# A change to a kernel

A Trainium2 kernel in Tile for eight cores. Each change is traced through the code before it is run; then its result is given, and at the end why.

## The inputs

From the reference program:

~~~python
kernel_name = 'mk_macaron_d1_jaxref_r2_50e679'
~~~

The reference program's inputs, by name, type and shape, before any split over the cores:

~~~text
L0_attn_x: bfloat16 [4, 4096, 512]
L0_attn_qkv_w: bfloat16 [1536, 512]
L0_attn_qkv_b: bfloat16 [1536]
L0_attn_rpb: bfloat16 [16, 25]
L0_attn_proj_w: bfloat16 [512, 512]
L0_attn_proj_b: bfloat16 [512]
L0_ffn_weight: bfloat16 [512, 512]
L0_ffn_bias: bfloat16 [512]
~~~

## The kernel

This version passes the check below.

~~~python
import concourse.bass as bass
from concourse import mybir
from concourse.libnrt import PhysicalAddress, get_dma_mask_from_physical, logical_to_physical_core_id
from concourse.masks import make_identity
A = mybir.AluOpType
F32 = mybir.dt.float32
BF = mybir.dt.bfloat16
I16 = mybir.dt.int16
ET = mybir.EngineType
ACT = mybir.ActivationFunctionType
AX = mybir.AxisListType.X
NTOK = 16384
OWN = 2048
HALO = 6
LOC = OWN + 2 * HALO
QH = 52
QP = 2 * QH
NB = 10
KPAD = 2092
QPAD = NB * 2 * QP
SCALE = 32 ** -0.5
EPS = 1e-5
def input_shard_spec():
    return {}
def kernel(tc, ins, outs):
    nc = tc.nc
    xin = ins["L0_attn_x"].rearrange("b l d -> (b l) d")
    wqkv, bqkv = ins["L0_attn_qkv_w"], ins["L0_attn_qkv_b"]
    rpb, wp, bp = ins["L0_attn_rpb"], ins["L0_attn_proj_w"], ins["L0_attn_proj_b"]
    wf, bf = ins["L0_ffn_weight"], ins["L0_ffn_bias"]
    out = outs[0].rearrange("b l d -> (b l) d")
    pid = nc.partition_id()
    import contextlib
    with contextlib.ExitStack() as es:
        ec = es.enter_context
        const = ec(tc.sbuf_pool(name="const", bufs=1))
        big = ec(tc.sbuf_pool(name="big", bufs=1))
        wk = ec(tc.sbuf_pool(name="wk", bufs=2))
        wa = ec(tc.sbuf_pool(name="wa", bufs=3))
        w4 = ec(tc.sbuf_pool(name="w4", bufs=4))
        sm = ec(tc.sbuf_pool(name="sm", bufs=6))
        cp = ec(tc.sbuf_pool(name="cp", bufs=4))
        xld = ec(tc.sbuf_pool(name="xld", bufs=5))
        pmm = ec(tc.psum_pool(name="pmm", bufs=2))
        ptr = ec(tc.psum_pool(name="ptr", bufs=2))
        psS = ec(tc.psum_pool(name="psS", bufs=2))
        pso = ec(tc.psum_pool(name="pso", bufs=2))
        def perm_view(ap):
            return ap.rearrange("p (b j) -> p j b", b=16)
        def jb(ap):
            return ap.rearrange("p (j b) -> p j b", b=16)
        ec(tc.manual_schedule(engines={ET.Pool}))
        gath = nc.dram_tensor("gath", [8, 8, 128, 1024], BF)
        xnT = big.tile([128, 4, KPAD], BF, name="xnT")
        QT = big.tile([128, 4, QPAD], BF, name="QT")
        KT = big.tile([128, 4, KPAD], BF, name="KT")
        aT = QT
        x1 = big.tile([128, 16, 512], BF, name="x1")
        x1h = big.tile([128, 512], BF, name="x1h")
        nc.gpsimd.memset(xnT[:, :, LOC:KPAD], 0.0)
        nc.gpsimd.memset(QT[:, :, OWN:QPAD], 0.0)
        nc.gpsimd.memset(KT[:, :, LOC:KPAD], 0.0)
        wfn = QT[:, :, 512:1024]
        for rt in range(4):
            nc.sync.dma_start(out=wfn[:, rt, :], in_=wf[:, :].rearrange("(b j) i -> j b i", j=32)[8 * rt:8 * rt + 8])
        xcur = {}
        def load_x(g):
            t = xld.tile([128, 2, 512], BF, name="xs")
            nc.sync.dma_start(out=t[:], in_=xin[bass.ds(pid * OWN + 256 * g, 256), :].rearrange("(p t) d -> p t d", t=2))
            xcur[g] = t
        load_x(0)
        xh = big.tile([12, 512], BF, name="xh")
        nc.sync.dma_start(out=xh[0:6, :], in_=xin[bass.ds((pid + 7) % 8 * OWN + (OWN - 6), 6), :])
        nc.sync.dma_start(out=xh[6:12, :], in_=xin[bass.ds((pid + 1) % 8 * OWN, 6), :])
        load_x(1)
        load_x(2)
        wqn = {}
        def load_wq(c):
            wqn[c] = KT[:, :, 512 * c:512 * c + 512]
            nc.scalar.dma_start(out=wqn[c], in_=wqkv[512 * c:512 * c + 512, :].rearrange("(t p) d -> p t d", p=128))
        load_wq(0)
        bq = const.tile([128, 12], BF, name="bq")
        nc.scalar.dma_start(out=bq[:], in_=bqkv[:].rearrange("(t p) -> p t", p=128))
        brq = const.tile([1, 512], BF, name="brq")
        nc.scalar.dma_start(out=brq[:], in_=bqkv[0:512].unsqueeze(0))
        rp = const.tile([16, 25], BF, name="rp")
        nc.scalar.dma_start(out=rp[:], in_=rpb[:, :])
        brow = const.tile([128, 2, 512], BF, name="brow")
        nc.scalar.dma_start(out=brow[:, 0, :], in_=bf[:].unsqueeze(0).broadcast_to([128, 512]))
        nc.scalar.dma_start(out=brow[:, 1, :], in_=bp[:].unsqueeze(0).broadcast_to([128, 512]))
        load_wq(1)
        load_wq(2)
        wpn = QT[:, :, 0:512]
        for rt in range(4):
            nc.sync.dma_start(out=wpn[:, rt, :], in_=wp[:, :].rearrange("(b j) i -> j b i", j=32)[8 * rt:8 * rt + 8])
        ident = const.tile([128, 128], BF, name="ident")
        make_identity(nc, ident[:])
        mhalf = const.tile([128, 1], F32, name="mhalf")
        nc.vector.memset(mhalf[:], -0.5)
        bqf = const.tile([128, 12], F32, name="bqf")
        nc.vector.tensor_copy(bqf[:], bq[:])
        hb = const.tile([128, 512], BF, name="hb")
        NV = 3
        vbuf = []
        for i in range(NV):
            vb = big.tile([128, 16, 33], BF, name=f"vb{i}")
            nc.gpsimd.memset(vb[:, :, 32:33], 1.0)
            vbuf.append(vb)
        NE = 6
        ebuf = []
        en = [0]
        for i in range(NE):
            eb = big.tile([128, 428], BF, name=f"eb{i}")
            nc.gpsimd.memset(eb[:, 416:428], 1.0)
            ebuf.append(eb)
        tmid = big.tile([128, 4, 4, QH], BF, name="tmid")
        tfull = big.tile([128, 4, 4, 6], BF, name="tfull")
        tfirst = big.tile([128, 4, 4, QH], BF, name="tfirst")
        tlast = big.tile([128, 4, 4, QH], BF, name="tlast")
        def tables():
            N = 128
            scr = [nc.dram_tensor(f"scr{k}", [16, 64, N], BF) for k in range(2)]
            er = const.tile([16, 2, N], BF, name="er")
            nc.gpsimd.memset(er[:], 0.0)
            exr = const.tile([16, 25], BF, name="exr")
            nc.scalar.activation(exr[:], rp[:], ACT.Exp)
            rev = const.tile([16, 25], BF, name="rev")
            for idx in range(25):
                nc.gpsimd.tensor_copy(rev[:, 24 - idx:25 - idx], exr[:, idx:idx + 1])
            nc.gpsimd.tensor_copy(er[:, 0, 0:1], rev[:, 18:19])
            nc.gpsimd.tensor_copy(er[:, 0, N - 12:N], rev[:, 6:18])
            nc.gpsimd.tensor_copy(er[:, 1, 0:7], rev[:, 18:25])
            nc.gpsimd.tensor_copy(er[:, 1, N - 18:N], rev[:, 0:18])
            for k in range(2):
                nc.sync.dma_start(out=scr[k][:, :, :], in_=er[:, k, :].unsqueeze(1).broadcast_to([16, 64, N]))
            def toep(s, i0, n, j):
                flat = s[:, :, :].rearrange("h a n -> h (a n)")
                v = flat[:, 0:64 * (N - 1)].rearrange("h (p m) -> p h m", m=N - 1)
                return v[:, :, i0:i0 + n].rearrange("p (r j) m -> p r j m", j=4)[:, :, j, :]
            for j in range(4):
                for half in range(2):
                    nc.sync.dma_start(out=tmid[64 * half:64 * half + 64, j, :, :], in_=toep(scr[0], 0, QH, j))
                    nc.sync.dma_start(out=tfull[64 * half:64 * half + 64, j, :, :], in_=toep(scr[1], 14 * half, 6, j))
            pm = const.tile([128, 1], F32, name="pm")
            nc.gpsimd.memset(pm[:], 1.0)
            def keep(p0, lo, hi):
                nc.gpsimd.affine_select(out=pm[p0:p0 + 64, :], in_=pm[p0:p0 + 64, :], pattern=[[0, 1]], compare_op=A.is_ge,
                                        fill=0.0, base=-lo, channel_multiplier=1)
                nc.gpsimd.affine_select(out=pm[p0:p0 + 64, :], in_=pm[p0:p0 + 64, :], pattern=[[0, 1]], compare_op=A.is_ge,
                                        fill=0.0, base=hi, channel_multiplier=-1)
            keep(0, 6, 18)
            keep(64, 13, 25)
            return pm
        def tables2(pm):
            var = big.tile([128, 2, 16, 6], BF, name="var")
            nc.vector.tensor_scalar(var[:, 0, :, :], tfull[:].rearrange("p j r i -> p (j r) i"), pm[:, 0:1], None, A.mult)
            for half, i0 in ((0, 0), (1, 14)):
                nc.vector.tensor_copy(var[64 * half:64 * half + 64, 1, :, :],
                                      tmid[64 * half:64 * half + 64].rearrange("p j r i -> p (j r) i")[:, :, i0:i0 + 6])
            sel = big.tile([128, 16, 6], BF, name="sel")
            nc.sync.dma_start(out=sel[0:64, :, :], in_=var[0:64, bass.ds(pid % 2, 1), :, :].rearrange("p o c i -> p (o c) i"))
            nc.sync.dma_start(out=sel[64:128, :, :], in_=var[64:128, bass.ds((pid + 1) % 2, 1), :, :].rearrange("p o c i -> p (o c) i"))
            nc.vector.tensor_copy(tfirst[:], tmid[:])
            nc.vector.tensor_copy(tlast[:], tmid[:])
            nc.vector.tensor_copy(tfirst[0:64].rearrange("p j r i -> p (j r) i")[:, :, 0:6], sel[0:64, :, :])
            nc.vector.tensor_copy(tlast[64:128].rearrange("p j r i -> p (j r) i")[:, :, 14:20], sel[64:128, :, :])
        def quant1(y, P, G):
            am = sm.tile([128, 2, 16], F32, name="am")[0:P, 0:G, :]
            nc.vector.tensor_reduce(am, y[0:P, 0:G, :].rearrange("p g (j b) -> p g b j", b=16), AX, A.max, apply_absolute_value=True)
            yield
            a = sm.tile([128, 2, 16], F32, name="a")[0:P, 0:G, :]
            nc.vector.tensor_scalar(a, am, 1.0 / 7.5, 1e-30, A.mult, A.max)
            rf = sm.tile([128, 2, 16], F32, name="rf")[0:P, 0:G, :]
            nc.vector.reciprocal(rf, a)
            d = sm.tile([128, 2, 16], BF, name="d")[0:P, 0:G, :]
            nc.vector.tensor_copy(d, rf)
            yield
            return am, a, d
        def quant2(st, y, am, a, d, P, G, rstd=None, post=1.0, veng=None):
            veng = veng or nc.gpsimd
            v = (w4 if st else wa).tile([128, 2, 512], BF, name=f"v{st}")
            for g in range(G):
                veng.tensor_tensor(jb(v[0:P, g, :]), jb(y[0:P, g, :]), d[:, g, :].unsqueeze(1).broadcast_to([P, 32, 16]), A.mult)
            sb = sm.tile([128, 2, 16], BF, name="sb")
            sbv = sb[0:P, 0:G, :]
            if rstd is not None:
                s = sm.tile([128, 2, 16], F32, name="s")[0:P, 0:G, :]
                nc.gpsimd.tensor_tensor(s, am, rstd[0:P, 0:G].unsqueeze(2).broadcast_to([P, G, 16]), A.mult)
                nc.gpsimd.tensor_scalar(sbv, s, 1e-30, None, A.max)
            else:
                nc.gpsimd.tensor_scalar(sbv, a, post, None, A.mult)
            yield
            vv = v[0:P, 0:G, :]
            Mv = wk.tile([128, 2, 512], BF, name="M")[0:P, 0:G, :]
            nc.vector.tensor_scalar(Mv.bitcast(I16), vv.bitcast(I16), 0x7f80, 0x40, A.bitwise_and, A.bitwise_or)
            nc.vector.tensor_scalar(Mv, Mv, 1.5, 16.0, A.max, A.mult)
            yield
            nc.vector.tensor_tensor(vv, vv, Mv, A.add)
            nc.vector.tensor_tensor(vv, vv, Mv, A.subtract)
            yield
            for g in range(G):
                nc.vector.tensor_tensor(jb(v[0:P, g, :]), jb(v[0:P, g, :]), sbv[:, g, :].unsqueeze(1).broadcast_to([P, 32, 16]), A.mult)
            yield
            return v
        def run(*gens):
            live = [g for g in gens if g is not None]
            while live:
                for g in list(live):
                    try:
                        next(g)
                    except StopIteration:
                        live.remove(g)
        wfT = const.tile([128, 4, 512], BF, name="wfT")
        wqT = const.tile([128, 4, 1536], BF, name="wqT")
        wpT = const.tile([128, 4, 512], BF, name="wpT")
        def prep_wf(g):
            y = wk.tile([128, 2, 512], BF, name="y1")
            for u in range(2):
                nc.scalar.copy(jb(y[:, u, :]), perm_view(wfn[:, 2 * g + u, :]))
            yield
            q = yield from quant1(y, 128, 2)
            wd = yield from quant2(1, y, *q, 128, 2, None, post=0.5, veng=nc.vector)
            for u in range(2):
                ps = ptr.tile([128, 4, 128], BF, name="tr")
                for k in range(4):
                    nc.tensor.transpose(ps[:, k, :], wd[:, u, 128 * k:128 * k + 128], ident[:])
                nc.scalar.copy(wfT[:, :, 128 * (2 * g + u):128 * (2 * g + u) + 128], ps[:])
                yield
        def prep_wq(c):
            for rt in range(4 * c, 4 * c + 4):
                src = wk.tile([128, 512], BF, name="wpm")
                nc.scalar.copy(jb(src[:]), perm_view(wqn[c][:, rt % 4, :]))
                ps = ptr.tile([128, 4, 128], BF, name="tr")
                for k in range(4):
                    nc.tensor.transpose(ps[:, k, :], src[:, 128 * k:128 * k + 128], ident[:])
                nc.scalar.copy(wqT[:, :, 128 * rt:128 * rt + 128], ps[:])
                yield
        bpe = const.tile([128, 512], BF, name="bpe")
        def prep_wp():
            for rt in range(4):
                ps = ptr.tile([128, 4, 128], BF, name="tr")
                for k in range(4):
                    nc.tensor.transpose(ps[:, k, :], wpn[:, rt, 128 * k:128 * k + 128], ident[:])
                nc.scalar.copy(wpT[:, :, 128 * rt:128 * rt + 128], ps[:])
                yield
            bvb = wk.tile([128, 4, 128], BF, name="bvb")
            nc.gpsimd.tensor_copy(bvb[:], bq[:, 8:12].unsqueeze(2).broadcast_to([128, 4, 128]))
            ps = pmm.tile([128, 512], F32, name="mm")
            for k in range(4):
                nc.tensor.matmul(ps[:], lhsT=bvb[:, k, :], rhs=wpT[:, k, :], start=(k == 0), stop=(k == 3))
            nc.vector.tensor_tensor(jb(bpe[:]), jb(ps[:]), perm_view(brow[:, 1, :]), A.add)
            yield
        def rstd_from(vals, P, G, scale, eps):
            with tc.high_priority(offset=400):
                ve = sm.tile([128, 2], F32, name="ve")
                nc.gpsimd.tensor_scalar(ve[0:P, 0:G], vals, scale, eps, A.mult, A.add)
                rs = sm.tile([128, 2], F32, name="rs")
                nc.gpsimd.tensor_tensor(rs[0:P, 0:G], ve[0:P, 0:G], mhalf[0:P, 0:1].broadcast_to([P, G]), A.pow)
            return rs
        Q2 = 7.5 * 7.5
        def ffn_mm(st, xd, P, G):
            ps = ptr.tile([128, 4, 2, 128], BF, name="tr")
            for g in range(G):
                for k in range(4):
                    nc.tensor.transpose(ps[:, k, g, 0:P], xd[0:P, g, 128 * k:128 * k + 128], ident[0:P, 0:P])
            xT = wk.tile([128, 4, 2, 128], BF, name=f"xT{st}")
            with tc.high_priority(offset=300):
                nc.scalar.copy(xT[:, :, 0:G, 0:P], ps[:, :, 0:G, 0:P])
            yield
            for g in range(G):
                po = pmm.tile([128, 512], F32, name="mm")
                for k in range(4):
                    nc.tensor.matmul(po[0:P, :], lhsT=xT[:, k, g, 0:P], rhs=wfT[:, k, :], start=(k == 0), stop=(k == 3))
                yield g, po
        res = {}
        def A1(g):
            halo = g < 0
            P, G = (12, 1) if halo else (128, 2)
            def src(u):
                return xh[:, :] if halo else xcur[g][:, u, :]
            mv = sm.tile([128, 2, 2], F32, name="mv")
            y = wk.tile([128, 2, 512], BF, name="y0")
            nm = sm.tile([128, 2], F32, name="nm")
            for u in range(G):
                st = sm.tile([128, 6], F32, name="st")
                nc.vector.bn_stats(st[0:P, :], src(u))
                nc.vector.bn_aggr(mv[0:P, u, :], st[0:P, :])
            nc.vector.tensor_scalar(nm[0:P, 0:G], mv[0:P, 0:G, 0], -1.0, None, A.mult)
            yield
            for u in range(G):
                nc.scalar.activation(jb(y[0:P, u, :]), perm_view(src(u)), ACT.Identity, bias=nm[0:P, u:u + 1])
            yield
            q = yield from quant1(y, P, G)
            res["A1", g] = (y, mv, q, src)
        def A1b(g, veng=None):
            P, G = (12, 1) if g < 0 else (128, 2)
            y, mv, q, src = res.pop(("A1", g))
            rs = rstd_from(mv[0:P, 0:G, 1], P, G, Q2, Q2 * EPS)
            xd = yield from quant2(0, y, *q, P, G, rs, veng=veng)
            xb = wk.tile([128, 2, 512], BF, name="xb")
            for u in range(G):
                nc.gpsimd.tensor_tensor(jb(xb[0:P, u, :]), perm_view(src(u)), jb(hb[0:P, :]), A.add)
            res["A", g] = (xd, xb)
            yield
        def A2(g):
            halo = g < 0
            P, G = (12, 1) if halo else (128, 2)
            xd, xb = res.pop(("A", g))
            sums = sm.tile([128, 2], F32, name="sums")
            ssq = sm.tile([128, 2], F32, name="ssq")
            nm2 = sm.tile([128, 2], F32, name="nm2")
            dsts = [x1h[0:P, :]] if halo else [x1[:, 2 * g + u, :] for u in range(G)]
            for it in ffn_mm(0, xd, P, G):
                if it is None:
                    yield
                    continue
                u, po = it
                with tc.high_priority(offset=300):
                    nc.vector.scalar_tensor_tensor(dsts[u], po[0:P, :], 1.0, xb[0:P, u, :], A.mult, A.add, accum_out=sums[0:P, u:u + 1])
                yield
            nc.vector.tensor_scalar(nm2[0:P, 0:G], sums[0:P, 0:G], -1.0 / 512, None, A.mult)
            for u in range(G):
                jk = wk.tile([128, 512], BF, name="jk")
                nc.scalar.activation(jk[0:P, :], dsts[u], ACT.Square, bias=nm2[0:P, u:u + 1], accum_out=ssq[0:P, u:u + 1])
            res["A2", g] = (dsts, nm2, ssq)
            yield
        def A2b(g):
            P, G = (12, 1) if g < 0 else (128, 2)
            dsts, nm2, ssq = res.pop(("A2", g))
            rs2 = rstd_from(ssq[0:P, 0:G], P, G, 1.0 / 512, EPS)
            yield
            xn = wk.tile([128, 2, 512], BF, name="xn")
            for u in range(G):
                with tc.high_priority(offset=300):
                    nc.vector.tensor_scalar(xn[0:P, u, :], dsts[u], nm2[0:P, u:u + 1], rs2[0:P, u:u + 1], A.add, A.mult)
            yield
            res["X", g] = (xn, dsts)
        def A3(g):
            halo = g < 0
            P, G = (12, 1) if halo else (128, 2)
            xn, dsts = res.pop(("X", g))
            ps = ptr.tile([128, 4, 2, 128], BF, name="tr")
            for u in range(G):
                for k in range(4):
                    nc.tensor.transpose(ps[:, k, u, 0:P], xn[0:P, u, 128 * k:128 * k + 128], ident[0:P, 0:P])
            if halo:
                nc.scalar.copy(xnT[:, :, 0:6], ps[:, :, 0, 0:6])
                nc.scalar.copy(xnT[:, :, OWN + 6:OWN + 12], ps[:, :, 0, 6:12])
            else:
                c = 6 + 256 * g
                with tc.high_priority(offset=300):
                    nc.scalar.copy(xnT[:, :, c:c + 256].rearrange("q k (p u) -> q k p u", u=2), ps[:].rearrange("q k u p -> q k p u"))
                for u in range(G):
                    with tc.high_priority(offset=-300):
                        nc.gpsimd.tensor_tensor(dsts[u], dsts[u], bpe[:], A.add)
            yield
        def B(g):
            c0, n = 6 + 256 * g, 256
            for r2 in range(2):
                ps = pmm.tile([128, 2, 256], F32, name="mm")
                for rr in range(2):
                    r = 2 * r2 + rr
                    for k in range(4):
                        nc.tensor.matmul(ps[:, rr, :], lhsT=wqT[:, k, 128 * r:128 * r + 128], rhs=xnT[:, k, c0:c0 + n],
                                         start=(k == 0), stop=(k == 3))
                for rr in range(2):
                    r = 2 * r2 + rr
                    with tc.high_priority(offset=300):
                        nc.scalar.activation(QT[:, r, c0 - 6:c0 - 6 + n], ps[:, rr, :], ACT.Identity, bias=bqf[:, r:r + 1])
                yield
                ps = pmm.tile([128, 2, 256], F32, name="mm")
                for rr in range(2):
                    r = 4 + 2 * r2 + rr
                    for k in range(4):
                        nc.tensor.matmul(ps[:, rr, :], lhsT=wqT[:, k, 128 * r:128 * r + 128], rhs=xnT[:, k, c0:c0 + n],
                                         start=(k == 0), stop=(k == 3))
                with tc.high_priority(offset=300):
                    nc.scalar.copy(KT[:, 2 * r2:2 * r2 + 2, c0:c0 + n], ps[:])
                yield
        def Bhalo():
            ps = pmm.tile([128, 4, 2, 6], F32, name="mm")
            for r in range(4):
                for e, c0 in enumerate((0, OWN + 6)):
                    for k in range(4):
                        nc.tensor.matmul(ps[:, r, e, :], lhsT=wqT[:, k, 512 + 128 * r:512 + 128 * r + 128],
                                         rhs=xnT[:, k, c0:c0 + 6], start=(k == 0), stop=(k == 3))
            for e, c0 in enumerate((0, OWN + 6)):
                nc.scalar.copy(KT[:, :, c0:c0 + 6], ps[:, :, e, :])
            yield
        def C(b):
            Es = []
            vbs = []
            for pr in range(2):
                q0 = QP * (2 * b + pr)
                vb = vbuf[(2 * b + pr) % NV]
                ps = pmm.tile([128, 512], F32, name="mm")
                for k in range(4):
                    for half in range(2):
                        s0 = q0 + QH * half
                        nc.tensor.matmul(ps[64 * half:64 * half + 64, :], lhsT=xnT[:, k, s0:s0 + 64],
                                         rhs=wqT[:, k, 1024:1536], start=(k == 0), stop=(k == 3))
                with tc.high_priority(offset=300):
                    nc.scalar.copy(vb[:, :, 0:32], ps[:].rearrange("p (h d) -> p h d", h=16))
                vbs.append(vb)
                yield
            for jp in range(2):
                sp = [psS.tile([128, 2, 4, QH], F32, name="S") for _ in range(2)]
                for pr in range(2):
                    for r in range(4):
                        for half in range(2):
                            s0 = QP * (2 * b + pr) + QH * half
                            for jj in range(2):
                                j = 2 * jp + jj
                                nc.tensor.matmul(sp[jj][64 * half:64 * half + 64, pr, r, :],
                                                 lhsT=KT[32 * j:32 * j + 32, r, s0:s0 + 64],
                                                 rhs=QT[32 * j:32 * j + 32, r, s0:s0 + QH], start=True, stop=True)
                yield
                for jj in range(2):
                    j = 2 * jp + jj
                    Ef = ebuf[en[0] % NE]
                    en[0] += 1
                    E = Ef[:, 0:416].rearrange("p (a r q) -> p a r q", a=2, r=4)
                    with tc.high_priority(offset=300):
                        nc.scalar.activation(E, sp[jj][:], ACT.Exp, scale=SCALE)
                    if b in (0, NB - 1):
                        for pr in range(2):
                            tab = tfirst if (b == 0 and pr == 0) else (tlast if (b == NB - 1 and pr == 1) else tmid)
                            nc.vector.tensor_tensor(E[:, pr], E[:, pr], tab[:, j], A.mult)
                    else:
                        with tc.high_priority(offset=300):
                            nc.vector.tensor_tensor(E, E, tmid[:, j].unsqueeze(1).broadcast_to([128, 2, 4, QH]), A.mult)
                    Es.append(Ef)
                    yield
            for pr in range(2):
                q0 = QP * (2 * b + pr)
                at = wk.tile([128, 16, 32], BF, name="at")
                for hf in range(2):
                    po = pso.tile([128, 8, 33], F32, name="po")
                    for hh in range(8):
                        h = 8 * hf + hh
                        j, r = h % 4, h // 4
                        for half in range(2):
                            e0 = QH * (4 * pr + r)
                            nc.tensor.matmul(po[64 * half:64 * half + 64, hh, :], lhsT=Es[j][64 * half:64 * half + 64, e0:e0 + 64],
                                             rhs=vbs[pr][64 * half:64 * half + 64, h, :], start=True, stop=True)
                    rc = sm.tile([128, 8], F32, name="rc")
                    with tc.high_priority(offset=300):
                        nc.vector.reciprocal(rc[:], po[:, :, 32])
                    with tc.high_priority(offset=300):
                        nc.vector.tensor_tensor(at[:, 8 * hf:8 * hf + 8, :], po[:, :, 0:32],
                                                rc[:].unsqueeze(2).broadcast_to([128, 8, 32]), A.mult)
                    yield
                ps2 = ptr.tile([128, 4, 128], BF, name="tr")
                for k in range(4):
                    nc.tensor.transpose(ps2[:, k, :], at[:, 4 * k:4 * k + 4, :].rearrange("p h d -> p (h d)"), ident[:])
                for half in range(2):
                    with tc.high_priority(offset=300):
                        nc.scalar.copy(aT[:, :, q0 + QH * half:q0 + QH * half + QH], ps2[:, :, 64 * half:64 * half + QH])
                yield
        def D1(t2):
            G = 2
            sums = sm.tile([128, 2], F32, name="sums")
            ssq = sm.tile([128, 2], F32, name="ssq")
            nm2 = sm.tile([128, 2], F32, name="nm2")
            x2 = w4.tile([128, 2, 512], BF, name="x2")
            y = wk.tile([128, 2, 512], BF, name="y1")
            for g in range(G):
                t = 2 * t2 + g
                ps = pmm.tile([128, 512], F32, name="mm")
                for k in range(4):
                    nc.tensor.matmul(ps[:], lhsT=aT[:, k, 256 * t2 + g:256 * t2 + 256:2], rhs=wpT[:, k, :], start=(k == 0), stop=(k == 3))
                with tc.high_priority(offset=300):
                    nc.vector.scalar_tensor_tensor(x2[:, g, :], ps[:], 1.0, x1[:, t, :], A.mult, A.add, accum_out=sums[:, g:g + 1])
                yield
            nc.vector.tensor_scalar(nm2[:, 0:G], sums[:, 0:G], -1.0 / 512, None, A.mult)
            for g in range(G):
                nc.vector.tensor_scalar(y[:, g, :], x2[:, g, :], nm2[:, g:g + 1], None, A.add)
                jk = wk.tile([128, 512], BF, name="jk")
                nc.scalar.activation(jk[:], x2[:, g, :], ACT.Square, bias=nm2[:, g:g + 1], accum_out=ssq[:, g:g + 1])
            yield
            q = yield from quant1(y, 128, G)
            res["D1", t2] = (y, ssq, q, x2)
        def D1b(t2, veng=None):
            y, ssq, q, x2 = res.pop(("D1", t2))
            rs = rstd_from(ssq[:, 0:2], 128, 2, Q2 / 512, Q2 * EPS)
            xd = yield from quant2(1, y, *q, 128, 2, rs, veng=veng)
            for g in range(2):
                nc.gpsimd.tensor_tensor(x2[:, g, :], x2[:, g, :], hb[:], A.add)
            res["D", t2] = (xd, x2)
            yield
        def D2(t2):
            xd, x2 = res.pop(("D", t2))
            mine = cp.tile([128, 2, 512], BF, name="mine")
            for it in ffn_mm(1, xd, 128, 2):
                if it is None:
                    yield
                    continue
                g, po = it
                with tc.high_priority(offset=300):
                    nc.vector.tensor_tensor(mine[:, g, :].rearrange("p (b j) -> p j b", b=16), jb(po[:]), jb(x2[:, g, :]), A.add)
                yield
            pending[t2] = mine
            yield
        pending = {}
        def send():
            rows = out[:, :].rearrange("(r c p t) d -> r c p (t d)", r=8, c=8, t=2)
            for arm in tc.SwitchCoreId([ET.Pool, ET.SP]):
                rank, base = arm.logical % 8, arm.logical - arm.logical % 8
                pas = [PhysicalAddress.from_phys(logical_to_physical_core_id(base + r, arm.node_id_4), node_id=arm.node_id_4)
                       for r in range(8)]
                masks = [get_dma_mask_from_physical(p.phys, pas[0].phys) for p in pas]
                for c, mine in pending.items():
                    if rank:
                        cc.remote_dma(gath[c, rank], mine[:].rearrange("p t d -> p (t d)"), remote_sem=cc.sems[c],
                                      pid=pas[0].pnc, routing_id=pas[0].rid, dma_engine_mask=masks[rank])
                    else:
                        if c == 0:
                            cc.wait_entry_barrier(synchronizes=[gath[:, :, :, :]])
                        nc.sync.dma_start(out=rows[0, c], in_=mine[:].rearrange("p t d -> p (t d)"))
                        cc.wait_inc(cc.sems[c], sum(m.bit_count() for m in masks[1:]), acquire=[gath[:, :, :, :]])
                        nc.sync.dma_start(out=rows[1:8, c], in_=gath[c, 1:8])
            pending.clear()
        def chain(*gens):
            for g in gens:
                yield from g
        pm = tables()
        run(prep_wf(0), prep_wf(1), A1(0), prep_wq(0))
        nc.gpsimd.tensor_scalar(jb(hb[:]), perm_view(brow[:, 0, :]), 0.5, None, A.mult)
        run(A1b(0, nc.vector), A1(1), prep_wq(1))
        run(A2(0), A1b(1, nc.vector), A1(-1), prep_wq(2))
        run(A2b(0), A1b(-1), A1(2), prep_wp())
        run(A2(-1))
        run(chain(A2b(-1), A3(-1)))
        tables2(pm)
        cc = ec(tc.collective(replica_groups=[list(range(8))], shared_outs=[gath[:, :, :, :]], sems=8))
        bat = {2: [0], 3: [1], 4: [2], 5: [3], 6: [4, 5], 7: [6], 8: [7], 9: [8, 9]}
        for s in range(1, 12):
            if s + 2 < 8:
                load_x(s + 2)
            if s == 2:
                run(Bhalo())
            gens = []
            if 1 <= s <= 8:
                if s > 1:
                    gens.append(chain(A2b(s - 1), A3(s - 1), B(s - 1)))
                else:
                    gens.append(chain(A3(0), B(0)))
            gens += [D2(s - 6)] if 6 <= s <= 11 else []
            gens += [A1b(s + 1)] if s + 1 <= 7 else []
            gens += [D1b(s - 5)] if 5 <= s <= 10 else []
            if s in bat:
                gens.append(chain(*[C(b) for b in bat[s]]))
            if s <= 7:
                gens.append(A2(s))
            if s == 11:
                gens += [D1b(6, nc.vector), D1b(7)]
            gens += [D1(t) for t in ([6, 7] if s == 10 else [s - 4] if 4 <= s <= 9 else [])]
            if s + 2 <= 7:
                gens.append(A1(s + 2))
            run(*gens)
            if pending:
                send()
        for t in (6, 7):
            run(D2(t))
            send()
        def cols(c, u):
            return slice(c + u, c + 256, 2)
        def logits_bounded():
            bd = const.tile([128, 128], BF, name="bd")
            nc.gpsimd.memset(bd[:], 0.0)
            for j in range(4):
                nc.gpsimd.memset(bd[32 * j:32 * j + 32, 32 * j:32 * j + 32], 1.0)
            bl = wk.tile([1, 512], BF, name="jk")
            nc.scalar.activation(bl[:], brq[:], ACT.Copy, scale=0.125)
            def mm4(lhs, rhs):
                ps = pmm.tile([128, 4, 128], F32, name="mm")
                for r in range(4):
                    nc.tensor.matmul(ps[:, r, :], lhsT=lhs[:, r, :], rhs=rhs[:, r, :], start=True, stop=True)
                return ps
            def keep(ps, name):
                t = wk.tile([128, 4, 128], BF, name=name)
                nc.vector.tensor_copy(t[:], ps[:])
                return t
            gr = []
            for o, name in ((0, "xn"), (512, "xb")):
                ps = pmm.tile([128, 4, 128], F32, name="mm")
                for r in range(4):
                    w = slice(o + 128 * r, o + 128 * r + 128)
                    for k in range(4):
                        nc.tensor.matmul(ps[:, r, :], lhsT=wqT[:, k, w], rhs=wqT[:, k, w], start=(k == 0), stop=(k == 3 and o > 0))
                    if o == 0:
                        nc.tensor.matmul(ps[:, r, :], lhsT=bl[:, w], rhs=bl[:, w], start=False, stop=True)
                t = wk.tile([128, 4, 128], BF, name=name)
                nc.vector.tensor_tensor(t[:], ps[:], bd[:].unsqueeze(1).broadcast_to([128, 4, 128]), A.mult)
                gr.append(t)
            gq, gk = gr
            m, mt = keep(mm4(gq, gk), "y0"), keep(mm4(gk, gq), "y1")
            for _ in range(2):
                m, mt = keep(mm4(mt, m), "y0"), keep(mm4(m, mt), "y1")
            col = const.tile([128, 2], F32, name="col")
            nc.vector.memset(col[:], 0.0)
            jk = wk.tile([128, 4, 128], BF, name="xb")
            nc.vector.scalar_tensor_tensor(jk[:], m[:], 1.0, mt[:], A.mult, A.mult, accum_out=col[:, 0:1])
            ra = sm.tile([16, 1], F32, name="ra")
            nc.vector.tensor_reduce(ra[:], rp[:], AX, A.max, apply_absolute_value=True)
            nc.vector.tensor_scalar(col[0:16, 1:2], ra[:], 20.0, None, A.is_le)
            ones = const.tile([128, 1], F32, name="ones")
            nc.vector.memset(ones[:], 1.0)
            ps = pmm.tile([1, 2], F32, name="mm")
            nc.tensor.matmul(ps[:], lhsT=ones[:], rhs=col[:], start=True, stop=True)
            ok = sm.tile([1, 2], F32, name="ok")
            nc.vector.tensor_scalar(ok[:, 0:1], ps[:, 0:1], (50.0 / (576 * SCALE * 1.1)) ** 16, None, A.is_le)
            nc.vector.tensor_scalar(ok[:, 1:2], ps[:, 1:2], 15.5, None, A.is_ge)
            flag = const.tile([1, 1], mybir.dt.int32, name="flag")
            nc.vector.tensor_tensor(flag[:], ok[:, 0:1], ok[:, 1:2], A.mult)
            return flag
        def true_max_path():
            L, NSTEP = 4096, 116
            tab = [x1[:, 4 * t:4 * t + 4, :].rearrange("p a (c k) -> p (a c) k", k=128) for t in range(3)]
            scr = nc.dram_tensor("scrq", [16, 128, 256], BF)
            row = const.tile([16, 256], BF, name="row")
            nc.vector.memset(row[:], 0.0)
            nc.vector.tensor_copy(row[:, 0:13], rp[:, 12:25])
            nc.vector.tensor_copy(row[:, 244:256], rp[:, 0:12])
            nc.sync.dma_start(out=scr[:, :, :], in_=row[:].unsqueeze(1).broadcast_to([16, 128, 256]))
            flat = scr[:, :, :].rearrange("h a n -> h (a n)")[:, 0:128 * 255].rearrange("h (p m) -> p h m", m=255)
            def mask(t, lo, hi, sign):
                v = tab[t][:, :, lo:hi]
                nc.gpsimd.affine_select(out=v, in_=v, pattern=[[0, 16], [sign, hi - lo]], compare_op=A.is_ge,
                                        fill=-1e30, base=6 + sign * lo, channel_multiplier=-sign)
            for t, (lo, hi) in enumerate(((13, 128), (0, 128), (0, 128))):
                nc.sync.dma_start(out=tab[t], in_=flat[:, :, 0:128])
                mask(t, lo, hi, -1)
                mask(t, 0, 115 if t == 2 else 128, 1)
            def windows(b0, b1, ts, rngs):
                t = xld.tile([128, 2, 512], BF, name="xs")
                for u, base in enumerate((b0, b1)):
                    nc.sync.dma_start(out=t[:, u, :], in_=xin[bass.ds(base, 128), :])
                xcur[7] = t
                run(chain(A1(7), A1b(7), A2(7), A2b(7), A3(7), B(7)))
                for u in range(2):
                    kc, qc = cols(6 + 1792, u), cols(1792, u)
                    ps = pmm.tile([128, 512], F32, name="mm")
                    for k in range(4):
                        nc.tensor.matmul(ps[:], lhsT=xnT[:, k, kc], rhs=wqT[:, k, 1024:1536], start=(k == 0), stop=(k == 3))
                    nc.scalar.copy(vbuf[u][:, :, 0:32], ps[:].rearrange("p (h d) -> p h d", h=16))
                    at = wk.tile([128, 16, 32], BF, name="at")
                    for j in range(4):
                        sp = psS.tile([128, 4, 128], F32, name="S")
                        for r in range(4):
                            nc.tensor.matmul(sp[:, r, :], lhsT=QT[32 * j:32 * j + 32, r, qc], rhs=KT[32 * j:32 * j + 32, r, kc],
                                             start=True, stop=True)
                        s = wk.tile([128, 4, 128], F32, name="y0")
                        nc.vector.scalar_tensor_tensor(s[:], sp[:], SCALE, tab[ts[u]][:, j:16:4, :], A.mult, A.add)
                        mx = sm.tile([128, 4], F32, name="mx")
                        nc.vector.tensor_reduce(mx[:], s[:], AX, A.max)
                        nc.vector.tensor_tensor(s[:], s[:], mx[:].unsqueeze(2).broadcast_to([128, 4, 128]), A.subtract)
                        pr = wk.tile([128, 4, 128], BF, name="jk")
                        nc.scalar.activation(pr[:], s[:], ACT.Exp)
                        pT = ptr.tile([128, 4, 128], BF, name="tr")
                        for r in range(4):
                            nc.tensor.transpose(pT[:, r, :], pr[:, r, :], ident[:])
                        pTs = wk.tile([128, 4, 128], BF, name="xn")
                        nc.vector.tensor_copy(pTs[:], pT[:])
                        po = pso.tile([128, 4, 33], F32, name="po")
                        for r in range(4):
                            nc.tensor.matmul(po[:, r, :], lhsT=pTs[:, r, :], rhs=vbuf[u][:, 4 * r + j, :], start=True, stop=True)
                        rc = sm.tile([128, 4], F32, name="rc")
                        nc.vector.reciprocal(rc[:], po[:, :, 32])
                        nc.vector.tensor_tensor(at[:, j:16:4, :], po[:, :, 0:32], rc[:].unsqueeze(2).broadcast_to([128, 4, 32]), A.mult)
                    ps2 = ptr.tile([128, 4, 128], BF, name="tr")
                    for k in range(4):
                        nc.tensor.transpose(ps2[:, k, :], at[:, 4 * k:4 * k + 4, :].rearrange("p h d -> p (h d)"), ident[:])
                    nc.scalar.copy(aT[:, :, qc], ps2[:])
                run(chain(D1(7), D1b(7), D2(7)))
                mine = pending.pop(7)
                for u, base in enumerate((b0, b1)):
                    lo, hi = rngs[u]
                    nc.sync.dma_start(out=out[bass.ds(base + lo, hi - lo), :], in_=mine[lo:hi, u, :])
            with tc.For_i(0, NTOK // L) as b:
                windows(b * L, b * L + (L - 128), (0, 2), ((0, 122), (6, 128)))
                with tc.For_i(0, 17) as i:
                    base = b * L + i * (2 * NSTEP)
                    windows(base + NSTEP, base + 2 * NSTEP, (1, 1), ((6, 122), (6, 122)))
        flag = logits_bounded()
        rv = nc.values_load(flag[0:1, 0:1], min_val=0, max_val=1)
        with tc.If(rv < 1):
            true_max_path()
~~~

## The check

Each version is built for the chip and then run in the instruction-level simulator with its race detector on. The run must end, and the outputs must be finite and agree with the reference within bounds. A version can fail by a data race, a semaphore race, a deadlock, NaN or inf, wrong values, a read of memory that it has not written, or a refusal by the build. The simulator fills memory that was never written with NaN and refuses most reads of bytes that still belong to an earlier tile. Tile gives a tile its slot at its first write; tiles of one tag take their slots in the order in which the code first writes them, while other ready work may be reordered; a deadlock over slots is found when the kernel is built. The race detector takes semaphore waits and drains, with what follows from them, as order. Queue order serves between TensorE's matmuls and transposes, except in the row-tile case below; on another engine it does not order a compute instruction's write after an earlier compute instruction's read, whatever the distance. It also counts as data races, when nothing orders them, two engines on one PSUM bank and 32-partition quadrant, reads included; two matmuls from different row tiles of one tiling mode into one bank and quadrant; and two Pool instructions in which different Q7 cores both read or both write the same 16 partitions, the cores being counted from each operand's start partition. A wait on an engine's compute instruction covers its earlier compute instructions. Most reads of SBUF or PSUM bytes last written under another tensor's name are refused, padding included.

## Change 1, to the kernel above

~~~diff
--- before.py
+++ after.py
@@ -18,6 +18,7 @@
 NB = 10
 KPAD = 2092
 QPAD = NB * 2 * QP
+NBC = 4
 SCALE = 32 ** -0.5
 EPS = 1e-5
 def input_shard_spec():
@@ -504,6 +505,13 @@
         pending = {}
         def send():
             rows = out[:, :].rearrange("(r c p t) d -> r c p (t d)", r=8, c=8, t=2)
+            for c in [c for c in pending if c < NBC]:
+                inc = cc.remote_dma_broadcast_einops(gath[c], pending.pop(c)[:].rearrange("p t d -> p (t d)"), remote_sem=cc.sems[c],
+                                                     repeat="R p f -> S R p f")
+                cc.wait_inc(cc.sems[c], inc, acquire=[gath[:, :, :, :]])
+                nc.sync.dma_start(out=rows[:, c], in_=gath[c])
+            if not pending:
+                return
             for arm in tc.SwitchCoreId([ET.Pool, ET.SP]):
                 rank, base = arm.logical % 8, arm.logical - arm.logical % 8
                 pas = [PhysicalAddress.from_phys(logical_to_physical_core_id(base + r, arm.node_id_4), node_id=arm.node_id_4)
@@ -514,7 +522,7 @@
                         cc.remote_dma(gath[c, rank], mine[:].rearrange("p t d -> p (t d)"), remote_sem=cc.sems[c],
                                       pid=pas[0].pnc, routing_id=pas[0].rid, dma_engine_mask=masks[rank])
                     else:
-                        if c == 0:
+                        if c == 0 and NBC == 0:
                             cc.wait_entry_barrier(synchronizes=[gath[:, :, :, :]])
                         nc.sync.dma_start(out=rows[0, c], in_=mine[:].rearrange("p t d -> p (t d)"))
                         cc.wait_inc(cc.sems[c], sum(m.bit_count() for m in masks[1:]), acquire=[gath[:, :, :, :]])
@@ -533,8 +541,8 @@
         run(chain(A2b(-1), A3(-1)))
         tables2(pm)
         cc = ec(tc.collective(replica_groups=[list(range(8))], shared_outs=[gath[:, :, :, :]], sems=8))
-        bat = {2: [0], 3: [1], 4: [2], 5: [3], 6: [4, 5], 7: [6], 8: [7], 9: [8, 9]}
-        for s in range(1, 12):
+        bat = {2: [0], 3: [1], 4: [2], 5: [3], 6: [4, 5], 7: [6, 7], 8: [8], 9: [9]}
+        for s in range(1, 11):
             if s + 2 < 8:
                 load_x(s + 2)
             if s == 2:
@@ -545,24 +553,22 @@
                     gens.append(chain(A2b(s - 1), A3(s - 1), B(s - 1)))
                 else:
                     gens.append(chain(A3(0), B(0)))
-            gens += [D2(s - 6)] if 6 <= s <= 11 else []
+            if s == 10:
+                gens.append(chain(D1(7), D1b(7, nc.vector), D2(7)))
+                gens.append(chain(D1b(6), D2(6)))
             gens += [A1b(s + 1)] if s + 1 <= 7 else []
-            gens += [D1b(s - 5)] if 5 <= s <= 10 else []
+            gens += [chain(D1b(s - 5), D2(s - 5))] if 5 <= s <= 8 else []
+            gens += [chain(D1b(4), D2(4), D1b(5), D2(5))] if s == 9 else []
             if s in bat:
                 gens.append(chain(*[C(b) for b in bat[s]]))
             if s <= 7:
                 gens.append(A2(s))
-            if s == 11:
-                gens += [D1b(6, nc.vector), D1b(7)]
-            gens += [D1(t) for t in ([6, 7] if s == 10 else [s - 4] if 4 <= s <= 9 else [])]
+            gens += [D1(t) for t in ([4, 5] if s == 8 else [6] if s == 9 else [s - 4] if 4 <= s <= 7 else [])]
             if s + 2 <= 7:
                 gens.append(A1(s + 2))
             run(*gens)
             if pending:
                 send()
-        for t in (6, 7):
-            run(D2(t))
-            send()
         def cols(c, u):
             return slice(c + u, c + 256, 2)
         def logits_bounded():
~~~

### Trace

1. The diff, hunk by hunk.
 - Hunk 1 adds the constant `NBC = 4`.
 - Hunk 2: in `send()`, chunks `c < NBC` go by `remote_dma_broadcast_einops` into `gath[c]` with `cc.sems[c]`. Then come a `wait_inc` and a sync DMA of `rows[:, c]`. An early return follows if `pending` is empty.
 - Hunk 3: `wait_entry_barrier` now runs only if `NBC == 0`, so never.
 - Hunk 4: `bat` becomes `7: [6, 7], 8: [8], 9: [9]`, and the loop ends at s = 10. This moves reads of `xnT`, `KT` and `QT` to earlier steps.
 - Hunk 5: `D1`, `D1b` and `D2` are rescheduled, touching tags `y1`, `x2`, `v1`, `mine`, `mm`, `tr` and the `sm` tags.
 - Hunk 6: the trailing `D2(t)`/`send()` loop goes.

2. Hunk 2, dictionary handling. `for c in [c for c in pending if c < NBC]` copies the keys before `pending.pop(c)`, so nothing mutates under iteration. `D2` runs once per step for t = 0 at s = 5, 1 at s = 6, 2 at s = 7 and 3 at s = 8. Each is the only entry of `pending`, so `return` follows. At s = 9, chunks 4 and 5 take the arm path. At s = 10, chunks 6 and 7 do. All eight chunks are sent once.

3. Hunk 2, semaphores. Each of the 8 semaphores serves one chunk: `cc.sems[0..3]` with the returned `inc`, and `cc.sems[4..7]` with the sum over seven masks. No semaphore is used by both paths. The expected value comes from the call itself as `inc`; its inner increments are not printed.

4. Hunk 2, shapes. `gath[c]` is [8, 128, 1024]. The source is `mine` viewed as [128, 2*512] = [128, 1024]. `rows[:, c]` has r = 8, p = 128 and (t d) = 1024, so the copy out matches. Every core now writes these rows in its own `out`; `true_max_path` also lets every core write `out`, so this is not a new kind of write. What the einops call does with `repeat` is not visible.

5. Hunk 3. Does core 0 lose its entry barrier? The first use of the collective is now the broadcast of chunk 0 on all cores. Whether that call waits for its peers before writing is inside the builder and not printed. This stays undecided, and the verdict does not rest on it.

6. Hunk 5, does each `D1` find its `aT` columns written? `C(b)` writes queries 208b to 208b + 208.
 - `D1(0)` to `D1(3)` run at s = 4 to 7 and need columns to 256, 512, 768 and 1024. Blocks finished by s = 3 to 6 reach 416, 624, 832 and 1248.
 - `D1(4)` and `D1(5)` at s = 8 need 1536; block 7 at s = 7 reaches 1664.
 - `D1(6)` at s = 9 needs 1792; block 8 at s = 8 reaches 1872.
 - `D1(7)` at s = 10 needs 2048; block 9 at s = 9 reaches 2080.
 All of these are emitted earlier, so this closes for `aT`.

7. Hunk 5, slots. `y1` has 2 slots. At s = 8, `y1(3)` is consumed by `D1b(3)`, while `y1(4)` and `y1(5)` are written. At s = 9, `D1b(4)` frees `y1(4)` in its first trip, and `D1(6)` takes that slot. `D1b(5)` frees `y1(5)` before `D1(7)` at s = 10. `x2` has 4 slots: at s = 8 tiles 3, 4 and 5 are live, and at s = 9 tiles 4, 5 and 6. `D2` pops the older ones. `mine` has 4 slots and at most two are pending. No cycle shows.

8. Hunk 4, do the earlier `C` blocks find their keys written? `A3(g)` writes `xnT[:, :, c:c + 256]` with `c = 6 + 256 * g`. `B(g)` writes `KT` on the same columns and `QT` on 256g to 256g + 256. `C(b)` reads up to column 208b + 104 + 52 + 64 = 208b + 220.

9. `C(7)` at s = 7 reads to 1456 + 220 = 1676, which needs `A3(6)`/`B(6)` (columns 1542 to 1798), emitted in the same step. The chain `A2b(6), A3(6), B(6)` takes trips 1-2, 3 and 4-7. `C(6)` has 2 + 6 + 6 = 14 yields, so `C(7)` first runs at trip 15. The writes come first, so this closes.

10. `C(8)` at s = 8 reads to 1664 + 220 = 1884. Columns 1798 to 2054 come only from `A3(7)` and `B(7)`, emitted in the same step by `chain(A2b(s - 1), A3(s - 1), B(s - 1))`. Here `C(8)` starts at trip 1 with no other block before it.
 - Trip 1: the chain runs `A2b(7)` to its first yield. `C(8)` with pr = 0 has q0 = 1664 and reads 1664:1728 and 1716:1780, all below 1798.
 - Trip 2: the chain writes `xn` and yields. `C(8)` with pr = 1 has q0 = 208 * 17/2 = 1768 and reads `xnT[:, k, s0:s0 + 64]` at 1768:1832 and 1820:1884.
 - Trip 3: only now does `A3(7)` emit `nc.scalar.copy(xnT[:, :, c:c + 256]...` with c = 1798.
 So the V matmul of trip 2 is emitted before the write of columns 1798 to 1883.

11. Correction of one expression in step 10: q0 is `QP * (2 * b + pr)` = 104 * 17 = 1768; the value stands.

12. Could another write have filled those columns? `xnT` gets `memset(xnT[:, :, LOC:KPAD])` from 2060, the halo copies at 0:6 and 2054:2060, and `A3(0..6)` up to 1798. None covers 1798 to 1883. Tile orders by the traced access sequence, so the later `A3(7)` becomes a write after a read and waits for the matmul. The matmul therefore reads bytes never written.

13. The same step goes on. At trip 3, `C(8)` reads `KT` up to 1884 and `QT` up to 1872 for the scores. `B(7)` writes `QT` 1792 onward and `KT` 1798 onward only in trips 4 to 7. The weight staging in `KT` ends at 1536 and that in `QT` at 1024, so these bytes are also unwritten. In the unchanged kernel `C(8)` ran at s = 9, after `B(7)`.

14. `C(9)` at s = 9 reads to 2092 = `KPAD`, after `B(7)`, `Bhalo` and the memsets, so it closes.

15. Weighing. The read of unwritten `xnT` columns in `C(8)` follows from emission order, so it is certain on every schedule. `KT` and `QT` repeat it a trip later. The simulator fills such bytes with NaN, so NaN would follow in the output, but the fault met is the read of memory never written. The unseen broadcast call is only an open question. The forecast is a failure by a read of unwritten memory at s = 8.

Verdict before the run: it reads memory that it has not written, or goes out of bounds (chance of passing: 4 in 100).

### Result

The version read memory that it had not written, or went out of bounds.

~~~text
concourse.bass_interp.WorkerFailure: Worker process crashed during simulation: 1 (exit code 1), 4 (exit code 1), 5 (exit code 1), 8 (exit code 1)
Worker 1 raised RuntimeError: Attempt to read data for sbuf tensor KT_141 (id: 8) accessed memory that's partially uninitialized
(The other workers' errors are in this exception's `raised`, and on stderr.)
~~~

## Trying a fix

Steps 10 and 13 found it. The message names `KT_141`, the tensor of step 13: `C(8)` reads `KT` to column 1884 before `B(7)` writes 1798 onward. `xnT` and `QT` share the cause. Block 8 must follow `B(7)` yet stay before `D1(6)` at s = 9.

~~~diff
--- before.py
+++ after.py
@@ -542,5 +542,5 @@
         tables2(pm)
         cc = ec(tc.collective(replica_groups=[list(range(8))], shared_outs=[gath[:, :, :, :]], sems=8))
-        bat = {2: [0], 3: [1], 4: [2], 5: [3], 6: [4, 5], 7: [6, 7], 8: [8], 9: [9]}
+        bat = {2: [0], 3: [1], 4: [2], 5: [3], 6: [4, 5], 7: [6, 7], 9: [9]}
         for s in range(1, 11):
             if s + 2 < 8:
@@ -551,5 +551,5 @@
             if 1 <= s <= 8:
                 if s > 1:
-                    gens.append(chain(A2b(s - 1), A3(s - 1), B(s - 1)))
+                    gens.append(chain(A2b(s - 1), A3(s - 1), B(s - 1), *([C(8)] if s == 8 else [])))
                 else:
                     gens.append(chain(A3(0), B(0)))
~~~

The chain emits all seven trips of `A2b(7)`, `A3(7)` and `B(7)` before `C(8)` starts, so columns 1798 to 1883 are written first. Block 8 still ends within step 8, so `D1(6)` finds `aT` complete to 1792. Still only one `C` runs at a time, and no tile is added. What remains open is the broadcast path and its missing explicit entry barrier, which the first fault may have hidden. Chance of passing: 79 in 100.

The patched version passed the check.

The pass confirms that block 8 behind `B(7)` cures the fault, and it leaves the rest of the change in place. It gives up the interleaving of `C(8)` with `A3(7)` and `B(7)` in emission. Block 8 could instead run at s = 9, if `D1(6)` were chained behind it; that was not run. The broadcast hunks passed only together with the rest; the patched version was not run on a chip.

## Why change 1 failed

The rule, from the code and the message: Tile orders accesses as the code emits them, so a read emitted before its only writer is never made to wait for it. Before change 1, `9: [8, 9]` put a step boundary between `B(7)` and `C(8)`: `run` ends all generators of s = 8 before s = 9 emits. A chip would be harmed: real keys and queries would hold old bytes (not run).

The trace in hindsight. Steps 10 and 13 decided it, by running the trips of `run` against column 1798. Step 15 puts the "read of unwritten `xnT` columns" first, with `KT` and `QT` repeating it a trip later; the printed error of worker 1 is on `KT`. Both reads are real. The order on the tensor engine is not shown: the V matmul likely waited for an `mm` slot while the score tiles had theirs. Step 1 miscounts the hunks: the diff has five, and its "Hunk 6" is the end of the fifth.

Steps 3, 4 and 5 left open the unprinted insides of the broadcast. The patched version keeps those hunks and passed, so they failed nothing in the simulator; a chip is not settled by that.

To carry over. When a block moves to an earlier step of interleaved generators, compare the highest column it reads with what its producers have emitted by that trip. Where it reads further, start it later or chain it behind the producer; `C(7)` at s = 7 needed neither, since it first runs at trip 15.
